# A change to a kernel

A Trainium2 kernel in raw Bass. Each change is traced through the code before it is run; then its result is given, and at the end why.

## The inputs

The reference program's inputs, by name, type and shape:

~~~text
x: float32 [8, 128, 128]
ctx_768: float32 [8, 128, 96]
mask_BxS_bf1: bool [8, 128]
mask_BxS2_bf1: bool [8, 128]
mask_BxS2_bk0: bool [8, 128]
L0_attn_Wq: float32 [128, 1024]
L0_attn_Wk: float32 [128, 1024]
L0_attn_Wv: float32 [128, 1024]
L0_attn_Wo: float32 [1024, 128]
L0_xattn_Wq: float32 [128, 512]
L0_xattn_Wk: float32 [96, 512]
L0_xattn_Wv: float32 [96, 512]
L0_xattn_Wout: float32 [512, 128]
L0_xattn_bout: float32 [128]
L0_ffn_router_w: float32 [8, 128]
L0_ffn_w1: float32 [8, 128, 512]
L0_ffn_b1: float32 [8, 512]
L0_ffn_w2: float32 [8, 512, 128]
L0_ffn_b2: float32 [8, 128]
L1_attn_Wq: float32 [16, 128, 64]
L1_attn_Wk: float32 [16, 128, 64]
L1_attn_Wv: float32 [16, 128, 64]
L1_attn_proj_w: float32 [128, 1024]
L1_attn_proj_b: float32 [128]
L1_xattn_Wq: float32 [128, 128]
L1_xattn_Wk: float32 [96, 128]
L1_xattn_Wv: float32 [96, 128]
L1_xattn_W_film_in: float32 [128, 256]
L1_xattn_b_film_in: float32 [256]
L1_xattn_W_film_out: float32 [128, 256]
L1_xattn_b_film_out: float32 [256]
L1_xattn_g_norm_in: float32 [128]
L1_xattn_b_norm_in: float32 [128]
L1_xattn_g_norm_out: float32 [128]
L1_xattn_b_norm_out: float32 [128]
L1_xattn_g_ffn: float32 [128]
L1_xattn_b_ffn: float32 [128]
L1_xattn_W1: float32 [128, 512]
L1_xattn_b1: float32 [512]
L1_xattn_W2: float32 [512, 128]
L1_xattn_b2: float32 [128]
L1_xattn_log_dt: float32 [128]
L1_xattn_A_re: float32 [128, 64]
L1_xattn_A_im: float32 [128, 64]
L1_xattn_C_re: float32 [128, 64]
L1_xattn_C_im: float32 [128, 64]
L1_xattn_D_skip: float32 [128]
L1_xattn_mod_gate: float32 []
L1_ffn_wqkv: float32 [2, 128, 1536]
L1_ffn_q_scale: float32 [2, 64]
L1_ffn_k_scale: float32 [2, 64]
L1_ffn_wo: float32 [2, 512, 128]
L1_ffn_ln_g: float32 [2, 128]
L1_ffn_ln_b: float32 [2, 128]
L1_ffn_w1: float32 [2, 128, 682]
L1_ffn_b1: float32 [2, 682]
L1_ffn_w2: float32 [2, 341, 128]
L1_ffn_b2: float32 [2, 128]
L2_attn_Wq: float32 [128, 128]
L2_attn_bq: float32 [128]
L2_attn_Wk: float32 [128, 128]
L2_attn_bk: float32 [128]
L2_attn_Wv: float32 [128, 128]
L2_attn_bv: float32 [128]
L2_attn_Wo: float32 [128, 128]
L2_attn_bo: float32 [128]
L2_attn_rel_k_emb: float32 [257, 8]
L2_attn_rel_v_emb: float32 [257, 8]
L2_xattn_Wq: float32 [128, 128]
L2_xattn_Wk: float32 [96, 128]
L2_xattn_Wv: float32 [96, 128]
L2_xattn_Wo: float32 [128, 128]
L2_ffn_gate_w: float32 [128, 8]
L2_ffn_w1: float32 [8, 128, 512]
L2_ffn_w2: float32 [8, 512, 128]
L3_attn_Wq_down: float32 [128, 1024]
L3_attn_Wk_down: float32 [128, 1024]
L3_attn_Wv_down: float32 [128, 1024]
L3_attn_Wq_up_c: float32 [64, 4]
L3_attn_Wq_up_e: float32 [64, 4]
L3_attn_Wk_up_c: float32 [64, 4]
L3_attn_Wk_up_e: float32 [64, 4]
L3_attn_Wv_up: float32 [64, 8]
L3_attn_Wc: float32 [128, 128]
L3_xattn_ln_x_g: float32 [96]
L3_xattn_ln_x_b: float32 [96]
L3_xattn_ln_l_g: float32 [128]
L3_xattn_ln_l_b: float32 [128]
L3_xattn_qn_g: float32 [64]
L3_xattn_kn_g: float32 [64]
L3_xattn_Wq: float32 [128, 128]
L3_xattn_Wkv: float32 [256, 96]
L3_xattn_Wlkv: float32 [256, 128]
L3_xattn_Wo: float32 [128, 128]
L3_xattn_bo: float32 [128]
L3_ffn_w_g: float32 [128, 8]
L3_ffn_c_fc: float32 [8, 128, 512]
L3_ffn_c_proj: float32 [8, 512, 128]
~~~

## The kernel

This version passes the check below. Parts that the changes do not touch are left out, as marked.

~~~python
import itertools
from contextlib import ExitStack
import numpy as np
import concourse.bass as bass
from concourse import mybir
LAYERS = (0, 1, 2, 3, 4, 5, 6, 7, 8, 9, 10, 11)
ALU = mybir.AluOpType
ACT = mybir.ActivationFunctionType
F32 = mybir.dt.float32
BF16 = mybir.dt.bfloat16
AX_X = mybir.AxisListType.X
ds = bass.ds
P = 128
B = 8
PAIRS = B // 2
D = 128
CTX = 96
BANK = 512
# ... lines 19 to 21 left out
    def __init__(self, sem, names, base=0):
        self.sem, self.names, self.now, self.base = sem, list(names), 0, base
        self.last_turn, self.left_out = None, []
        assert len(set(self.names)) == len(self.names)
    def leave_out(self, turn, names):
        self.last_turn, self.left_out = turn, [n for n in names if n in self.names]
    def turn(self):
        return len(self.names)
# ... lines 30 to 42 left out
    def at(self, name, it=0):
        place = self.names.index(name)
        if isinstance(it, int) and it == self.last_turn:
            place -= sum(n in self.left_out for n in self.names[:place])
        return (it + 1) * len(self.names) + (self.base + place + 1)
class Core:
    def __init__(self, nc, ctx):
        self.nc, self.ctx, self.counts = nc, ctx, {}
        self.ln_sem = {n: self.sem(f"ln_{n}") for n in ("dve", "pool", "pe", "act")}
        self.ln_passed = dict.fromkeys(self.ln_sem, 0)
    def sbuf(self, name, shape, dt=F32):
        return self.ctx.enter_context(self.nc.sbuf_tensor(name, shape, dt))
    def sem(self, name):
        return self.ctx.enter_context(self.nc.semaphore(name))
    def marks(self, name, names):
        return Marks(self.sem(name), names)
    def count(self, name):
        if name not in self.counts:
            self.counts[name] = Count(self.sem(name))
        self.counts[name].base = self.counts[name].raised
        return self.counts[name]
    def loop_marks(self, name, names, loops):
        count = self.count(name)
# ... lines 66 to 74 left out
    def load_table(self, func):
        self.nc.scalar.activation(self.unused[:, :], self.ones[:, 0:1], func)
# ... lines 77 to 81 left out
    def __init__(self, tensor):
        self.tensor, self.at = tensor, 0
    def take(self, *shape):
        n = int(np.prod(shape))
        ap = self.tensor[:, self.at:self.at + n]
        self.at += n
        assert self.at <= self.tensor.shape[1], self.at
        if len(shape) == 2:
            ap = ap.rearrange("p (a b) -> p a b", a=shape[0])
        if len(shape) == 3:
            ap = ap.rearrange("p (a b c) -> p a b c", a=shape[0], b=shape[1])
        return ap
def for_heads(bias, n=4):
    return bias.unsqueeze(1).broadcast_to([bias.shape[0], n, bias.shape[1]])
def layer_l0_xattn(core, tag, w):
    nc, ps, norm = core.nc, core.ps, NormInBlock(core)
    H, K = 8, 64
    CH = H * K // P
# ... lines 100 to 105 left out
    shift, prob = c.take(2, BANK), c.take(H, P)
# ... lines 107 to 110 left out
    half = lambda h: slice(h * BANK, h * BANK + BANK)
    (ones_set, x_out, biased, filled, emptied, scores, tops, shifted, turned, exped, valued, inverse, normed, added) = (
        core.count(n) for n in (
            "ones_set", "x_out", "x_biased", "bank_filled", "bank_emptied", "attn_scores", "attn_tops", "attn_shifted",
            "attn_turned", "attn_exped", "attn_valued", "attn_inverse", "attn_normed", "attn_added"))
    TURNS = range(-1, B + 2)
    first = [("k", 0, i) for i in range(CH)] + [("v", 0), ("q", 0, 0), ("q", 0, 1)]
# ... lines 118 to 126 left out
    with nc.Block(tag, no_gpsimd_drain=True) as block:
# ... lines 128 to 288 left out
class Count:
    def __init__(self, sem):
        self.sem, self.raised, self.base = sem, 0, 0
    def up(self, by=1):
        self.raised += by
        return by
    def at(self, n, by=1):
        return self.base + (n + 1) * by
class NormInBlock:
    EVENTS = ("stats", "aggr", "eps", "rstd", "xn", "turned")
    def __init__(self, core, src=None, out=None, earlier=None):
        self.core, self.nc = core, core.nc
        self.src, self.out = core.x if src is None else src, core.xn if out is None else out
        self.halves = 0 if earlier is None else earlier.halves + 2
        counts = [core.count(f"norm_{n}") for n in self.EVENTS] if earlier is None else earlier.counts
        self.counts = counts
        self.stats, self.aggr, self.eps, self.rstd, self.xn, self.turned = counts
    def batch(self, count, b):
        return count.at(self.halves * (B // 2) + b)
    def half(self, count, h):
        return count.at(self.halves + h)
    def dve_stats(self, dve, h):
        nc, core, half = self.nc, self.core, B // 2
# ... lines 312 to 321 left out
        core, half = self.core, B // 2
# ... lines 323 to 327 left out
    def dve(self, dve):
        for h in range(2):
            self.dve_stats(dve, h)
        for h in range(2):
            self.dve_xn(dve, h)
    def pool(self, pool, h):
        core, half = self.core, B // 2
        pool.wait_ge(self.eps.sem, self.half(self.eps, h))
        rows = slice(half * h, half * h + half)
        self.nc.gpsimd.tensor_tensor(core.ln_rstd[:, rows], core.ln_ve[:, rows], core.ln_half[:, rows], ALU.pow) \
            .then_inc(self.rstd.sem, self.rstd.up())
    def pe(self, pe, h, bank):
        for b in range(B // 2 * h, B // 2 * (h + 1)):
            pe.wait_ge(self.xn.sem, self.batch(self.xn, b))
            t = self.nc.tensor.transpose(self.core.ps[bank][:, b % 4 * P:(b % 4 + 1) * P], self.out[:, b, :],
                                         self.core.ident[:, :])
        t.then_inc(self.turned.sem, self.turned.up())
class SmallHeads:
    STEPS = 2 * B
    EVENTS = ("scores", "tops", "shifted", "turned", "exped", "valued", "outs", "back", "inverse", "normed",
              "turned_out", "outT", "projected", "added")
    def __init__(self, core, c, wo, more=None, o=None):
        self.core, self.nc, self.wo = core, core.nc, wo
# ... lines 351 to 356 left out
        self.prob = self.take_prob(c)
# ... lines 358 to 488 left out
    def act(self, act, scale):
        for p in range(self.STEPS + 3):
            if p < self.STEPS:
                self.act_exp(act, p, scale)
            if p % 2 == 0 and 0 <= (p - 4) // 2 < B:
                self.act_outT(act, (p - 4) // 2, 7)
            if p % 2 == 0 and 0 <= (p - 2) // 2 < B:
                self.act_outs(act, (p - 2) // 2)
def layer_l2_xattn(core, tag, w):
    nc, ps, norm = core.nc, core.ps, NormInBlock(core)
# ... lines 499 to 502 left out
    ones_set, keys_made, values_made, keys_out, keys_read, keys_out1, values_out, x_out, queries_made, queries_out = (
        core.count(n) for n in ("ones_set", "keys_made", "values_made", "keys_out", "keys_read",
                                                "keys_out1", "values_out", "x_out", "queries_made", "queries_out"))
    half = lambda h: slice(h * BANK, h * BANK + BANK)
    made = lambda bank: ps[bank][:, :].rearrange("p (b h d) -> p b h d", b=4, h=16)
    with nc.Block(tag, no_gpsimd_drain=True) as block:
        @block.gpsimd
        def _(pool):
            nc.gpsimd.memset(sm.vaug[:, :, :, 8:9], 1.0).then_inc(ones_set.sem, ones_set.up())
            for h in range(2):
                norm.pool(pool, h)
            pool.wait_ge(keys_read.sem, keys_read.at(0))
            for i in range(4):
                nc.gpsimd.tensor_scalar(sm.km[:, i, half(1)], keys, of_four[:, i:i + 1], None, ALU.mult) \
                    .then_inc(keys_out1.sem, keys_out1.up())
# ... lines 518 to 576 left out
def layer_l3_attn(core, tag, w):
    nc, ps, norm = core.nc, core.ps, NormInBlock(core)
    c = Carve(core.scratch)
    down = [w.take(8, P) for _ in range(3)]
# ... lines 581 to 586 left out
    (ones_set, eff_made, eff_out, x_out, made, rotated, k_summed, q_summed, keys_out, values_made, values_out) = (
        core.count(n) for n in ("ones_set", "eff_made", "eff_out", "x_out", "made", "rotated",
                                                "k_summed", "q_summed", "keys_out", "values_made", "values_out"))
    half = lambda h: slice(h * BANK, h * BANK + BANK)
    ORDER = (("k", eff_k[:, 0, :]), ("ks", eff_k[:, 1, :]), ("q", eff_q[:, 0, :]), ("qs", eff_q[:, 1, :]))
    with nc.Block(tag, no_gpsimd_drain=True) as block:
# ... lines 593 to 683 left out
class Link:
    def __init__(self, eng, chain):
        self.eng, self.chain, self.n = eng, chain, 0
    def __call__(self, *instructions):
        for ins in instructions:
            ins.then_inc(self.chain.sem, self.chain.up())
            self.n += 1
        self.eng.wait_ge(self.chain.sem, self.chain.at(self.n - 1))
def unit(m, name, n, it, units):
    return m.at(f"{name}{n % units}", it if n >= 0 else it - 1)
class Route:
    BANK_OF_SCORES = 7
    def __init__(self, core, tag, c, w):
        self.core, self.nc, self.tag = core, core.nc, tag
        self.wr, self.tri = w.take(8), w.take(P)
        self.gates, self.val, self.prob = c.take(8, B), c.take(B, 8), c.take(B, 8)
        self.spare, self.top, self.col, self.total = c.take(B, 16), c.take(B, 8), c.take(B), c.take(B)
        self.picks, self.before = [c.take(B, 8) for _ in range(2)], [c.take(B, 8) for _ in range(2)]
        self.chain, self.scored, self.shifted, self.exped, self.picked, self.counted, self.done = (
            core.count(f"route_{n}") for n in ("chain", "logits", "shifted", "exp", "picks", "counts", "by_token"))
    def scores(self, n=0):
        at = 64 * n
        return self.core.ps[self.BANK_OF_SCORES][:, at:at + 64]
    def by_batch(self, ap):
        return ap.rearrange("p (b e) -> p b e", e=8)
    def pe(self, pe):
        for b in range(B):
            mm = self.nc.tensor.matmul(self.scores()[:, b * 8:(b + 1) * 8], self.core.xnT[:, b * P:(b + 1) * P], self.wr,
                                       start=True, stop=True)
        mm.then_inc(self.scored.sem, self.scored.up())
    def pe_counts(self, pe):
        pass
    def act(self, act):
        act.wait_ge(self.shifted.sem, self.shifted.at(0))
        self.nc.scalar.activation(self.prob, self.prob, ACT.Exp).then_inc(self.exped.sem, self.exped.up())
    def dve_shift(self, dve, link):
        nc, scores = self.nc, self.by_batch(self.scores())
# ... lines 721 to 724 left out
    def dve(self, dve):
        nc, prob, pick = self.nc, self.prob, self.picks[0]
        link = Link(dve, self.chain)
        self.dve_shift(dve, link)
        dve.wait_ge(self.exped.sem, self.exped.at(0))
        link(nc.vector.tensor_reduce(self.col, prob, AX_X, ALU.add))
        link(nc.vector.reciprocal(self.col, self.col))
        link(nc.vector.tensor_tensor(prob, prob, over_experts(self.col), ALU.mult))
        pick_top(nc, link, prob, self.spare, self.top, pick, 2, -1.0)
        link(nc.vector.tensor_tensor(pick, pick, prob, ALU.mult))
        link(nc.vector.tensor_tensor(self.total, self.top[:, :, 0], self.top[:, :, 1], ALU.add))
# ... lines 736 to 744 stand in the diff
            self.nc.tensor.matmul(self.scores(k), self.tri, self.picks[k].rearrange("p b e -> p (b e)"),
                                  start=True, stop=False)
            mm = self.nc.tensor.matmul(self.scores(k), self.core.ones[:, :],
# ... lines 748 to 765 stand in the diff
            link(nc.vector.tensor_tensor(before[0][:, b, :], before[0][:, b - 1, :], first[:, b - 1, :], ALU.add))
        link(nc.vector.tensor_tensor(before[1][:, 0, :], before[0][:, B - 1, :], first[:, B - 1, :], ALU.add))
        for b in range(1, B):
            v = nc.vector.tensor_tensor(before[1][:, b, :], before[1][:, b - 1, :], second[:, b - 1, :], ALU.add)
# ... lines 770 to 782 stand in the diff
    E, HC = 8, 4
    UNITS, COUNTS_AT, ASIDE_AT = 2 * E, 2, 4
    UP_BANKS, Y_BANKS = (0, 1, 2, 3), (4, 5, 6)
    wa, wb = [c.take(HC * P) for _ in range(2)], [c.take(HC, D) for _ in range(2)]
    hT = [c.take(HC, BANK) for _ in range(2)]
    half = lambda h: slice(h * BANK, h * BANK + BANK)
    x_out, up_made, up_out, down_made, added = (core.count(n) for n in (
        "x_out", "expert_up", "expert_act", "expert_down", "expert_added"))
    loads = [core.count(f"expert_weights{s}") for s in range(2)]
    with nc.Block(tag, no_gpsimd_drain=True) as block:
        @block.sync
        def _(sp):
            for e in range(E):
                if e >= 2:
                    sp.wait_ge(down_made.sem, down_made.at(2 * (e - 2) + 1))
                load = loads[e % 2]
                sp.dma_start(wa[e % 2], w1[e]).then_inc(load.sem, load.up(16))
                sp.dma_start(wb[e % 2].rearrange("p c d -> p (c d)"), w2[e]).then_inc(load.sem, load.up(16))
        @block.gpsimd
        def _(pool):
            for h in range(2):
                norm.pool(pool, h)
            if other is not None:
                pool.wait_ge(norm.xn.sem, norm.batch(norm.xn, B - 1))
                for h in range(2):
                    other.pool(pool, h)
        @block.tensor
        def _(pe):
            def up(u):
                e, h = u // 2, u % 2
                if h == 0:
                    pe.wait_ge(loads[e % 2].sem, loads[e % 2].at(e // 2, 32))
                for i in range(HC):
                    if u > 0:
                        pe.wait_ge(up_out.sem, up_out.at((u - 1) * HC + i))
                    nc.tensor.matmul(ps[UP_BANKS[i]][:, :], wa[e % 2][:, i * P:(i + 1) * P], core.xnT[:, half(h)],
                                     start=True, stop=True).then_inc(up_made.sem, up_made.up())
            def down(u):
                e, h = u // 2, u % 2
                pe.wait_ge(up_out.sem, up_out.at(u * HC + HC - 1))
                if u >= 3:
                    pe.wait_ge(added.sem, added.at(u - 3))
                for t in range(4):
                    for i in range(HC):
                        mm = nc.tensor.matmul(ps[Y_BANKS[u % 3]][:, t * P:(t + 1) * P], hT[h][:, i, t * P:(t + 1) * P],
# ... lines 828 to 856 left out
        def _(dve):
# ... lines 858 to 863 left out
            for u in range(UNITS):
# ... lines 865 to 867 left out
                if u >= 2:
                    dve.wait_ge(added.sem, added.at(u - 2))
# ... lines 870 to 874 left out
                v.then_inc(added.sem, added.up())
def pe_logits(core, pe, tag, wr, done):
    pe.wait_ge(*core.w_loaded[tag])
    for b in range(B):
        mm = core.nc.tensor.matmul(core.ps[0][:, b * 8:(b + 1) * 8], core.xnT[:, b * P:(b + 1) * P], wr,
                                   start=True, stop=True)
    mm.then_inc(done.sem, done.up())
def over_experts(col):
    return col.unsqueeze(2).broadcast_to([P, B, 8])
def dve_softmax(core, dve, link, prob, col, logits_done, shifted, exp_done, done):
# ... lines 885 to 888 left out
    nc.vector.tensor_tensor(prob, logits, over_experts(col), ALU.subtract).then_inc(shifted.sem, shifted.up())
# ... lines 890 to 892 left out
    nc.vector.tensor_tensor(prob, prob, over_experts(col), ALU.mult).then_inc(done.sem, done.up())
    dve.wait_ge(done.sem, done.at(0))
# ... lines 895 to 899 left out
    link(m)
    link(nc.vector.memset(top[:, :, k:8], low))
    for b in range(B):
        m = nc.vector.match_replace(spare[:, b, :], top[:, b, :], spare[:, b, :], low)
    link(m)
    link(nc.vector.tensor_tensor(out, values, spare[:, :, 0:8], ALU.not_equal))
def layer_l2_ffn(core, tag, w, w1, w2):
    c = Carve(core.scratch)
# ... lines 908 to 915 stand in the diff
    CAP = int(P * 2.0 / E) + 1
    N = B * CAP
    PARTS = ((0, 3), (3, 6), (6, 8))
    c = Carve(core.scratch)
    wr, b1, b2, tri, order = w.take(E), w.take(E, HC), w.take(E), w.take(P), w.take(CAP)
    placed, scored = w.take(B, E, CAP), w.take(B, E, CAP)
    given = [w.take(B, P)[0:CAP * (last - first)] for first, last in PARTS]
    wa, wb = c.take(E, HC * P), c.take(E, HC, D)
    taken, yT = c.take(E, B, CAP), c.take(B, E, CAP)
    hT = [c.take(HC, N) for _ in range(2)]
    y = c.take(B, D)
    prob, col, mask, place = c.take(B, E), c.take(B), c.take(B, E), c.take(B, E)
    own, left, top = c.take(P)[0:64, :], c.take(P)[0:64, :], c.take(8)[0:64, :]
    UP_BANKS, DOWN_BANKS, TURN_BANK, OUT_BANKS = (0, 1, 2), (3, 4), 5, (6, 7)
    half = lambda h: slice(h * BANK, h * BANK + BANK)
    flat = lambda ap: ap.rearrange("p a b -> p (a b)")
    (chain, logits_done, shifted, exp_done, ready, turned, chosen, back, masked, counted, x_out, weights_loaded, found,
     weighed, gathered, copied, up, gelu, down, down_out, filled, emptied, spread, added) = (
        core.count(n) for n in (
            "route_chain", "route_logits", "route_shifted", "route_exp", "route_by_token", "route_by_expert",
            "route_chosen", "route_gates", "route_picks", "route_counts", "x_out", "rows_loaded", "attn_tops",
            "attn_shifted", "attn_scores", "qk_out", "attn_projected", "attn_exped", "attn_valued", "attn_outs",
            "bank_filled", "bank_emptied", "attn_turned", "attn_added"))
    turns = [("given", k, h) for k in range(3) for h in range(2)] + [("out", k, h) for k in range(3) for h in range(2)]
    at = {1: {0: turns[0], 1: turns[1]}, 2: {0: turns[2], 1: turns[3]}, 3: {0: turns[4], 1: turns[5]},
          5: {0: turns[6], 1: turns[7]}, 7: {0: turns[8], 1: turns[9]}, 9: {0: turns[10], 1: turns[11]}}
    spread_at = {6: 0, 8: 1, 10: 2}
    with nc.Block(tag, no_gpsimd_drain=True) as block:
        @block.sync
        def _(sp):
            for n in range(2):
                four = slice(4 * n, 4 * n + 4)
                sp.dma_start(wa[:, four, :], w1[four].rearrange("e p f -> p e f")) \
                    .then_inc(weights_loaded.sem, weights_loaded.up(16))
                sp.dma_start(wb[:, four].rearrange("p e c d -> p e (c d)"), w2[four].rearrange("e p f -> p e f")) \
                    .then_inc(weights_loaded.sem, weights_loaded.up(16))
        @block.gpsimd
        def _(pool):
            for h in range(2):
                norm.pool(pool, h)
            pool.wait_ge(weighed.sem, weighed.at(3))
            conv_kernels(core, pool, 2)
        @block.tensor
        def _(pe):
# ... lines 960 to 981 left out
            def turn(task):
                kind, k, h = task
# ... lines 984 to 986 left out
                first, last = PARTS[k]
# ... lines 988 to 1047 left out
        def _(dve):
# ... lines 1049 to 1067 left out
            spots = [a.rearrange("p b e c -> p (b e) c") for a in (placed, scored)]
# ... lines 1069 to 1078 left out
            def empty(task):
                kind, k, h = task
# ... lines 1081 to 1102 left out
def layer_l0_attn(core, tag, w):
    nc, ps, norm = core.nc, core.ps, NormInBlock(core)
    CH, K = 8, 64
    c = Carve(core.scratch)
    wqT, wo, wk, wvT = w.take(CH, P), w.take(CH, D), w.take(CH * P), w.take(CH, P)
    both = c.take(2 * CH, D)
    ek, ekT, us, gg, mm = c.take(CH, P), c.take(CH * P), c.take(CH * P), c.take(CH, D), c.take(D)
    top, tot, inv = c.take(2, CH), c.take(2, CH), c.take(2, CH)
    K_BANKS, T_BANKS, U_BANKS, G_BANKS = (0, 1), (2, 3), (4, 5), (6, 7)
    half = lambda h: slice(h * BANK, h * BANK + BANK)
# ... lines 1113 to 1115 left out
     sums_act, heads_made, inverse, scaled, joined, joined_out, projected, added) = (
        core.count(n) for n in (
            "x_out", "keys_out1", "keys_out", "keys_made", "attn_tops", "attn_exped", "attn_turned", "qk_out",
            "exped_left", "queries_made", "queries_out", "attn_shifted", "attn_scores", "attn_inverse", "attn_normed",
            "attn_valued", "attn_outs", "attn_projected", "attn_added"))
    with nc.Block(tag, no_gpsimd_drain=True) as block:
        @block.gpsimd
        def _(pool):
            for h in range(2):
                norm.pool(pool, h)
            conv_kernels(core, pool, 0)
# ... lines 1127 to 1265 left out
def layer_l1_attn(core, tag, w):
    nc, ps, norm = core.nc, core.ps, NormInBlock(core)
    H, K, UNITS, STEPS = 16, 64, B // 2, 2 * B
# ... lines 1269 to 1275 left out
    shift, prob = c.take(2, BANK), c.take(8, P)
# ... lines 1277 to 1280 left out
    tokens = lambda ap: ap.rearrange("p (b t) -> p b t", b=2)
    rows = lambda n: slice(K * n, K * n + K)
    half = lambda h: slice(h * BANK, h * BANK + BANK)
    (ones_set, x_out, filled, emptied, stored, loaded0, loaded1, scores, tops, shifted, turned, exped, valued, inverse,
     normed, added) = (
        core.count(n) for n in (
            "ones_set", "x_out", "bank_filled", "bank_emptied", "v_stored", "v_loaded0", "v_loaded1",
            "attn_scores", "attn_tops", "attn_shifted", "attn_turned", "attn_exped", "attn_valued", "attn_inverse",
            "attn_normed", "attn_added"))
# ... lines 1290 to 1302 left out
    with nc.Block(tag, no_gpsimd_drain=True) as block:
# ... lines 1304 to 1329 left out
        def _(pe):
# ... lines 1331 to 1336 left out
            def project(u, m):
# ... lines 1338 to 1342 left out
                else:
                    weight, first = (wq, 4 * (m - 4)) if m < 8 else (wk, 4 * (m - 8))
# ... lines 1345 to 1353 left out
            for n in TURNS:
# ... lines 1355 to 1363 left out
                if 0 <= n + 1 < STEPS:
                    u, first = (n + 1) // 4, (n + 1) % 4 * 4
# ... lines 1366 to 1494 left out
    def __init__(self, core, out):
        super().__init__(core, out=out)
        self.first, self.chained = core.count("norm_first"), core.count("chained")
    def pool(self, pool, h):
        core, tt, rows = self.core, self.nc.gpsimd.tensor_tensor, slice(B // 2 * h, B // 2 * (h + 1))
# ... lines 1500 to 1502 left out
        link = Link(pool, self.chained)
# ... lines 1504 to 1509 left out
def layer_l3_xattn(core, tag, w):
    nc, ps = core.nc, core.ps
    H, K, STEPS = 2, 64, B // 2
# ... lines 1513 to 1521 left out
    shift, prob = c.take(2, BANK), c.take(8, P).rearrange("p (h n) t -> p h n t", h=2)
# ... lines 1523 to 1997 left out
def layer_l1_ffn(core, tag, w):
    nc, ps = core.nc, core.ps
    DEPTH, HID, H, K, HF = 2, 341, 8, 64, D // 2
    WIDTHS = [P, P, HID - 2 * P]
    CHUNKS = len(WIDTHS)
# ... lines 2003 to 2005 left out
    GATED_BANKS, DOWN_BANK = (((0, 1), (2, 3), (0, 1)), ((2, 3), (6, 7), (2, 3))), (5, 1)
# ... lines 2007 to 2207 left out
            def down(d, h):
                pe.wait_ge(gated.sem, gated.at(chunk_at(d, h, CHUNKS - 1)))
                for t in range(4):
                    for i, m in enumerate(WIDTHS):
                        mm = nc.tensor.matmul(ps[DOWN_BANK[h]][:, t * P:(t + 1) * P], hT[h][0:m, i, t * P:(t + 1) * P],
                                              w2[d][0:m, i, :], start=(i == 0), stop=(i == CHUNKS - 1))
                mm.then_inc(down_made.sem, down_made.up())
# ... lines 2215 to 2391 left out
            def add(d, g):
                dve.wait_ge(projected.sem, projected.at(g))
                if d > 0:
                    dve.wait_ge(joined.sem, joined.at(2 * (d - 1) + g % 8 // 4))
                nc.vector.tensor_tensor(res[:, g % 8, :], res[:, g % 8, :], ps[O_BANKS[1]][:, Y_AT:Y_AT + D], ALU.add) \
                    .then_inc(added.sem, added.up())
# ... lines 2398 to 2492 left out
SSM = 64
TAPS = 16
SEGMENTS = P // TAPS
# ... lines 2496 to 2527 left out
def conv_kernels(core, pool, part):
    nc, s = core.nc, core.ssm
    N, R, S = SSM, TAPS, SEGMENTS
# ... lines 2531 to 2534 left out
    wa = c.take(S, 2 * N)
# ... lines 2536 to 2582 left out
class StateSpace:
    def __init__(self, core):
# ... lines 2585 to 2594 left out
def top_attention(core, tag, c, spare, toe, wq, wk, wv, film, film_bias, gate, g_in, b_in, u, scale_out, shift_out):
    nc, ps, norm = core.nc, core.ps, NormInBlock(core)
    H, K, TOP = 4, 32, 32
# ... lines 2598 to 2621 left out
        def _(sp):
            sp.dma_start(core.conv_dram.ap(), core.conv_kp).then_inc(taps.sem, 16)
            sp.wait_ge(taps.sem, taps.base + 16)
            CHN = 16
            for n in range(D // CHN):
                src = bass.AP(tensor=core.conv_dram.ap().tensor, offset=n * CHN * 2 * P,
                              ap=[[1, P], [2 * P, CHN], [1, P]])
                sp.dma_start(toe[:, n * CHN:(n + 1) * CHN, :], src).then_inc(rows.sem, 16)
# ... lines 2630 to 2836 left out
def state_space_out(core, tag, c, toe, u, scale_out, shift_out, w1, w2, b1, b2, gf, bf, g_out, b_out):
    nc, ps = core.nc, core.ps
    GROUPS, HC = D // 16, 4
    mid = NormInBlock(core, c.take(B, D), core.xn)
    y = mid.src
    last = NormInBlock(core, u, core.xn, earlier=mid)
    turns = c.take(2 * 4, P)
    hT = [toe[:, 16 * n:16 * n + 16, :].rearrange("p (i a) t -> p i (a t)", i=HC) for n in range(2)]
# ... lines 2845 to 2851 left out
    with nc.Block(tag, no_gpsimd_drain=True) as block:
# ... lines 2853 to 2922 left out
        def _(dve):
# ... lines 2924 to 2938 left out
            for h in range(2):
# ... lines 2940 to 2942 left out
                nc.vector.tensor_tensor(part, part, ps[4 + h][:, :], ALU.add).then_inc(summed.sem, summed.up())
                dve.wait_ge(summed.sem, summed.at(h))
# ... lines 2945 to 2947 left out
                dve.wait_ge(last.xn.sem, last.batch(last.xn, B // 2 * h + B // 2 - 1))
# ... lines 2949 to 2951 left out
                nc.vector.tensor_tensor(core.x[:, in_half(h), :], core.x[:, in_half(h), :], part, ALU.add) \
                    .then_inc(added.sem, added.up())
def layer_l1_xattn(core, tag, w):
# ... lines 2955 to 2957 left out
    w1, w2, b1, b2, gf, bf = w.take(4 * P), w.take(4, D), w.take(4), w.take(D), w.take(1), w.take(1)
# ... lines 2959 to 2965 left out
def wide(*parts):
    out = []
    for a in parts:
        a = np.asarray(a)
        a = a.reshape(a.shape[0], -1)
        out.append(np.pad(a, ((0, P - a.shape[0]), (0, 0))))
    return np.ascontiguousarray(np.concatenate(out, 1))
def rows(a):
    a = np.asarray(a)
    return a.reshape(-1, P, a.shape[-1]).transpose(1, 0, 2).reshape(P, -1)
def lay_weights(i):
    g = {k: np.asarray(v) for k, v in i.items()}
    every = lambda a: np.broadcast_to(a[None], (P, a.shape[0]))
    lay = {}
    lay["l0_xattn"] = wide(g["L0_xattn_Wq"], g["L0_xattn_Wk"], g["L0_xattn_Wv"],
                           rows(g["L0_xattn_Wout"]), every(g["L0_xattn_bout"]))
    of_four = (np.arange(P)[:, None] % 32 // 8 == np.arange(4)[None, :]).astype(np.float32)
# ... lines 2983 to 2989 stand in the diff
    heads = lambda a: a.transpose(1, 0, 2).reshape(D, 16 * 64)
    proj = g["L1_attn_proj_w"].T.reshape(16, 64, D).transpose(1, 0, 2)
    lay["l1_attn"] = wide(*[heads(g[f"L1_attn_W{n}"]) for n in "qkv"], np.concatenate([proj, proj]),
                          g["L1_attn_proj_b"][:, None])
    twice = lambda a: np.concatenate([a, a])[:, None]
    lkv = g["L3_xattn_Wlkv"].T
    lay["l3_xattn"] = wide(g["L3_xattn_Wq"].T, lkv, g["L3_xattn_Wkv"].T, g["L3_xattn_Wo"].T, every(g["L3_xattn_bo"]),
                           *[g[f"L3_xattn_ln_{n}"][:, None] for n in ("x_g", "x_b", "l_g", "l_b")],
                           twice(g["L3_xattn_qn_g"]), twice(g["L3_xattn_kn_g"]))
    parts = [*xpos_tables(), np.eye(P, k=1, dtype=np.float32)]
# ... lines 3000 to 3019 left out
    placed = np.where(of_four > 0, g[n + "bq"][:, None], 0).astype(np.float32)
# ... lines 3021 to 3060 left out
def build(nc, x_in, ctx_in, ctxk_in, masks_in, text_in, ssm_in, out, weights, experts):
    names = [LAYER_NAMES[n] for n in LAYERS]
    with ExitStack() as ctx:
# ... lines 3064 to 3077 left out
        core.text_bytes = core.sbuf("text_bytes", [P, B], mybir.dt.uint8)
        core.scratch = core.sbuf("scratch", [P, SCRATCH])
        wbuf = [core.sbuf(f"weights{n}", [P, WEIGHTS]) for n in range(2)]
        core.conv_kp = core.sbuf("conv_kernels_sb", [P, 2 * P])[:, :]
        core.ssm = StateSpace(core)
        core.unused = core.sbuf("unused", [P, 1])
        core.ln_half = core.sbuf("ln_half", [P, B])
        core.ident_bf, core.causal_bf = core.sbuf("ident_bf", [P, P], BF16), core.sbuf("causal_bf", [P, P], BF16)
        core.band_bf = core.sbuf("band_bf", [P, P], BF16)
        core.ones_bf = core.sbuf("ones_bf", [P, P], BF16)
        core.key_bias, core.lat_key_bias = core.sbuf("key_bias", [P, B * P], BF16), core.sbuf("lat_bias", [P, B, 2 * P], BF16)
        core.ps = [ctx.enter_context(nc.psum_tensor(f"bank{n}", [P, BANK], F32)) for n in range(8)]
# ... lines 3090 to 3101 stand in the diff
            eng.dma_start(wbuf[n % 2][:, 0:width], weights[name]).then_inc(buffer_loaded[n % 2], 16)
        with nc.Block("start", no_gpsimd_drain=True) as block:
            @block.sync
            def _(sp):
                sp.dma_start(core.ssm.inputs, ssm_in).then_inc(core.ssm.loaded, 16)
                sp.dma_start(wbuf[0][:, 0:FIRST], weights[names[0]][:, 0:FIRST]).then_inc(core.first_loaded, 16)
                sp.dma_start(core.x[:, :, :], x_in.rearrange("b s d -> s b d")).then_inc(core.x_loaded, 16)
                sp.dma_start(wbuf[0][:, FIRST:first_width], weights[names[0]][:, FIRST:]).then_inc(buffer_loaded[0], 16)
                sp.dma_start(core.ctxT[:CTX, :], ctx_in).then_inc(core.inputs_loaded, 16)
                sp.dma_start(core.mask_bytes[:, :], masks_in.broadcast_to([P, 2 * B * P])) \
# ... lines 3112 to 3117 stand in the diff
            @block.vector
            def _(dve):
# ... lines 3120 to 3125 stand in the diff
                nc.gpsimd.memset(core.ident_bf[:, :], 0.0).then_inc(constants, 1)
                nc.gpsimd.memset(core.causal_bf[:, :], 0.0).then_inc(constants, 1)
                nc.gpsimd.memset(core.band_bf[:, :], 0.0).then_inc(constants, 1)
                pool.wait_ge(constants, 3)
                nc.gpsimd.affine_select(out=core.ident_bf[:, :], in_=core.ident_bf[:, :], compare_op=ALU.not_equal,
                                        fill=1.0, base=0, pattern=[[-1, P]], channel_multiplier=1)
                nc.gpsimd.affine_select(out=core.causal_bf[:, :], in_=core.causal_bf[:, :], compare_op=ALU.is_ge,
                                        fill=-FAR, base=0, pattern=[[-1, P]], channel_multiplier=1)
                nc.gpsimd.affine_select(out=core.band_bf[:, :], in_=core.band_bf[:, :], compare_op=ALU.is_ge,
                                        fill=-FAR, base=0, pattern=[[-1, P]], channel_multiplier=1) \
                    .then_inc(constants, 1)
                pool.wait_ge(constants, 4)
                nc.gpsimd.affine_select(out=core.band_bf[:, :], in_=core.band_bf[:, :], compare_op=ALU.is_ge,
                                        fill=-FAR, base=64, pattern=[[1, P]], channel_multiplier=-1)
                nc.gpsimd.memset(core.ident[:, :], 0.0).then_inc(prepared, 1)
# ... lines 3141 to 3153 left out
        with nc.Block("finish", no_gpsimd_drain=True) as block:
            @block.sync
            def _(sp):
                sp.dma_start(out.rearrange("b s d -> s b d"), core.x[:, :, :]).then_inc(stored, 16)
                sp.wait_ge(stored, 16)
# ... lines 3159 to 3163 left out
def kernel(**inputs):
# ... lines 3165 to 3175 left out
    lay = lay_weights(g)
# ... lines 3177 to 3189 left out
~~~

## The check

Each version is built for the chip and then run in the instruction-level simulator with its race detector on. The run must end, and the outputs must be finite and agree with the reference within bounds. A version can fail by a data race, a semaphore race, a deadlock, NaN or inf, wrong values, a read of memory that it has not written, or a refusal by the build. The simulator fills memory that was never written with NaN and refuses most reads of bytes that still belong to an earlier tile.

## Change 1, to the kernel above

~~~diff
--- before.py
+++ after.py
@@ -736,9 +736,21 @@
         link(nc.vector.reciprocal(self.total, self.total))
         nc.vector.tensor_tensor(self.gates.rearrange("p e b -> p b e"), pick, over_experts(self.total), ALU.mult) \
             .then_inc(self.done.sem, self.done.up())
-class RouteWithCapacity(Route):
+class RouteToPlaces(Route):
     CAP = int(2 * 1.25 * B * P // 8)
     CAP += CAP % 2
+    FIRST, LAST = 2, 7
+    ROWS = (LAST - FIRST) * CAP
+    def __init__(self, core, tag, c, w):
+        super().__init__(core, tag, c, w)
+        n = self.LAST - self.FIRST
+        self.first_row, self.unread = w.take(2 * B, n), w.take(2 * B)
+        self.both = c.take(2 * B, 8)
+        self.picks = [self.both[:, B * k:B * k + B, :] for k in range(2)]
+        self.spots, self.row, self.given = c.take(2 * B, n), c.take(2 * B), c.take(2 * B)
+        self.placed, self.sourced = core.count("route_chosen"), core.count("route_gates")
+    def by_choice(self, ap):
+        return ap.rearrange("p (k e) -> p k e", e=8)
     def pe_counts(self, pe):
         pe.wait_ge(self.picked.sem, self.picked.at(0))
         for k in range(2):
@@ -748,18 +760,14 @@
                                        self.before[k].rearrange("p b e -> p (b e)"), start=False, stop=True)
         mm.then_inc(self.counted.sem, self.counted.up())
     def dve(self, dve):
-        nc, val, prob, before = self.nc, self.val, self.prob, self.before
+        nc, val, prob, before, both = self.nc, self.val, self.prob, self.before, self.both
         first, second = self.picks
+        some = slice(self.FIRST, self.LAST)
         link = Link(dve, self.chain)
         self.dve_shift(dve, link)
         link(nc.vector.tensor_copy(val, self.by_batch(self.scores())))
         pick_top(nc, link, val, self.spare, self.top, second, 2, -3.0e38)
         pick_top(nc, link, val, self.spare, self.top, first, 1, -3.0e38)
-        dve.wait_ge(self.exped.sem, self.exped.at(0))
-        link(nc.vector.tensor_tensor(prob, prob, second, ALU.mult))
-        link(nc.vector.tensor_reduce(self.total, prob, AX_X, ALU.add))
-        link(nc.vector.reciprocal(self.total, self.total))
-        link(nc.vector.tensor_tensor(prob, prob, over_experts(self.total), ALU.mult))
         link(nc.vector.tensor_tensor(second, second, first, ALU.subtract))
         link(nc.vector.memset(before[0][:, 0, :], 0.0))
         for b in range(1, B):
@@ -770,13 +778,33 @@
             if b < B - 1:
                 link(v)
         v.then_inc(self.picked.sem, self.picked.up())
+        dve.wait_ge(self.exped.sem, self.exped.at(0))
+        link(nc.vector.tensor_tensor(val, first, second, ALU.add))
+        link(nc.vector.tensor_tensor(prob, prob, val, ALU.mult))
+        link(nc.vector.tensor_reduce(self.total, prob, AX_X, ALU.add))
+        link(nc.vector.reciprocal(self.total, self.total))
+        link(nc.vector.tensor_tensor(prob, prob, over_experts(self.total), ALU.mult))
         dve.wait_ge(self.counted.sem, self.counted.at(0))
+        counts = self.by_choice(self.core.ps[self.BANK_OF_SCORES][:, 0:2 * B * 8])
+        link(nc.vector.scalar_tensor_tensor(out=both, in0=counts, scalar=self.CAP + 0.5, in1=both, op0=ALU.is_lt,
+                                            op1=ALU.mult))
+        link(nc.vector.tensor_tensor(self.spots, counts[:, :, some], self.first_row, ALU.add))
+        link(nc.vector.tensor_tensor(self.spots, self.spots, both[:, :, some], ALU.mult))
+        link(nc.vector.tensor_reduce(self.row, self.spots, AX_X, ALU.add))
+        link(nc.vector.tensor_tensor(self.row, self.row, self.unread, ALU.add))
+        nc.vector.tensor_copy(self.core.places[:, :], self.row).then_inc(self.placed.sem, self.placed.up())
+        link(nc.vector.tensor_tensor(val, first, second, ALU.add))
+        nc.vector.tensor_tensor(self.gates.rearrange("p e b -> p b e"), val, prob, ALU.mult) \
+            .then_inc(self.done.sem, self.done.up())
+    def dve_sources(self, dve):
+        nc, both = self.nc, self.both
+        some = slice(self.FIRST, self.LAST)
+        link = Link(dve, self.chain)
+        link(nc.vector.tensor_scalar(self.core.sources[:, :], self.row, self.ROWS - 1.0, None, ALU.min))
         for k in range(2):
-            link(nc.vector.scalar_tensor_tensor(out=self.picks[k], in0=self.by_batch(self.scores(k)),
-                                                scalar=self.CAP + 0.5, in1=self.picks[k], op0=ALU.is_lt, op1=ALU.mult))
-        link(nc.vector.tensor_tensor(first, first, second, ALU.add))
-        nc.vector.tensor_tensor(self.gates.rearrange("p e b -> p b e"), first, prob, ALU.mult) \
-            .then_inc(self.done.sem, self.done.up())
+            link(nc.vector.tensor_tensor(self.spots[:, B * k:B * k + B, :], self.picks[k][:, :, some],
+                                         self.prob[:, :, some], ALU.mult))
+        nc.vector.tensor_reduce(self.given, self.spots, AX_X, ALU.add).then_inc(self.sourced.sem, self.sourced.up())
 def mixture(core, tag, c, w1, w2, act_func, route, aside=None):
     nc, ps, x, norm = core.nc, core.ps, core.x, NormInBlock(core)
     other = None if aside is None else NormInBlock(core, aside, aside, earlier=norm)
@@ -908,8 +936,202 @@
     mixture(core, tag, c, w1, w2, ACT.Gelu_apprx_tanh, Route(core, tag, c, w),
             aside=core.ctxk)
 def layer_l3_ffn(core, tag, w, w1, w2):
+    nc, ps, x, norm = core.nc, core.ps, core.x, NormInBlock(core)
+    E, HC = 8, 4
     c = Carve(core.scratch)
-    mixture(core, tag, c, w1, w2, ACT.Gelu, RouteWithCapacity(core, tag, c, w))
+    route = RouteToPlaces(core, tag, c, w)
+    CAP, FIRST, LAST, ROWS = route.CAP, route.FIRST, route.LAST, route.ROWS
+    TILES = -(-ROWS // P)
+    dense = lambda experts: [(e, h) for e in experts for h in range(2)]
+    jobs = dense(range(FIRST)) + [(e, None) for e in range(FIRST, LAST)] + dense(range(LAST, E))
+    A, Z = 2 * FIRST, 2 * FIRST + LAST - FIRST
+    COUNTS_AT = 1
+    UP_BANKS, Y_BANKS, TURN_BANK = (0, 1, 2, 3), (4, 5, 6), 7
+    wa, wb = c.take(E, HC * P), c.take(E, HC, D)
+    hT = [c.take(HC, BANK) for _ in range(2)]
+    taken, takenT = c.take(TILES, D), c.take(TILES * P)
+    made, back = [c.take(3, D) for _ in range(2)], c.take(2 * B, D)
+    half = lambda h: slice(h * BANK, h * BANK + BANK)
+    flat = lambda ap: ap.rearrange("p a b -> p (a b)")
+    groups = [slice(g, min(g + 4, TILES)) for g in range(0, TILES, 4)]
+    x_out, up_made, up_out, down_made, added, filled, emptied = (core.count(n) for n in (
+        "x_out", "expert_up", "expert_act", "expert_down", "expert_added", "bank_filled", "bank_emptied"))
+    loads = [core.count(f"expert_weights{n}") for n in range(2)] + [core.count("rows_loaded")]
+    load_of = lambda e: loads[min(e, 2)]
+    put, stored = core.count("rows_put"), core.count("rows_stored")
+    fetched = [core.count(f"rows_fetched{g}") for g in range(4)]
+    returned = [core.count(f"rows_returned{g}") for g in range(4)]
+    N = lambda j: BANK if jobs[j][1] is not None else CAP
+    with nc.Block(tag, no_gpsimd_drain=True) as block:
+        @block.sync
+        def _(sp):
+            for e in range(2):
+                sp.dma_start(wa[:, e, :], w1[e]).then_inc(loads[e].sem, loads[e].up(16))
+                sp.dma_start(flat(wb[:, e]), w2[e]).then_inc(loads[e].sem, loads[e].up(16))
+            for rest in (slice(2, 5), slice(5, 8)):
+                sp.dma_start(wa[:, rest, :], w1[rest].rearrange("e p f -> p e f")) \
+                    .then_inc(loads[2].sem, loads[2].up(16))
+                sp.dma_start(wb[:, rest].rearrange("p e c d -> p e (c d)"), w2[rest].rearrange("e p f -> p e f")) \
+                    .then_inc(loads[2].sem, loads[2].up(16))
+            sp.wait_ge(put.sem, put.at(2 * B - 1, 16))
+            for g, tiles in enumerate(groups):
+                sp.dma_start(taken[:, tiles, :], core.taken_dram[tiles.start * P:tiles.stop * P, :]
+                             .rearrange("(t p) d -> p t d", p=P)).then_inc(fetched[g].sem, fetched[g].up(16))
+            for j in range(A, Z):
+                s = j - A
+                sp.wait_ge(added.sem, added.at(j))
+                sp.dma_start(core.made_dram[s * CAP:s * CAP + 2 * P, :].rearrange("(t p) d -> p t d", p=P),
+                             made[s % 2][:, 0:2, :]).then_inc(stored.sem, stored.up(16))
+                sp.dma_start(core.made_dram[s * CAP + 2 * P:s * CAP + CAP, :], made[s % 2][0:CAP - 2 * P, 2, :]) \
+                    .then_inc(stored.sem, stored.up(16))
+        @block.gpsimd
+        def _(pool):
+            for h in range(2):
+                norm.pool(pool, h)
+            pool.wait_ge(core.taken_cleared, 16)
+            pool.wait_ge(norm.xn.sem, norm.batch(norm.xn, B - 1))
+            pool.wait_ge(route.placed.sem, route.placed.at(0))
+            for b in range(B):
+                for k in range(2):
+                    n = B * k + b
+                    nc.gpsimd.indirect_dma_start(core.taken_dram, bass.IndirectOffsetOnAxis(core.places[:, n:n + 1], 0),
+                                                 core.xn[:, b, :], None).then_inc(put.sem, put.up(16))
+            pool.wait_ge(route.sourced.sem, route.sourced.at(0))
+            pool.wait_ge(stored.sem, stored.at(2 * (LAST - FIRST) - 1, 16))
+            for b in range(B):
+                for k in range(2):
+                    n = B * k + b
+                    nc.gpsimd.indirect_dma_start(back[:, n, :], None, core.made_dram,
+                                                 bass.IndirectOffsetOnAxis(core.sources[:, n:n + 1], 0)) \
+                        .then_inc(returned[b // 2].sem, returned[b // 2].up(16))
+        @block.tensor
+        def _(pe):
+            def up(j):
+                e, h = jobs[j]
+                pe.wait_ge(load_of(e).sem, load_of(e).at(0, 32) if e < 2 else load_of(e).at(0, 64))
+                tokens = takenT[:, (e - FIRST) * CAP:(e - FIRST) * CAP + CAP] if h is None else core.xnT[:, half(h)]
+                for i in range(HC):
+                    if j > 0:
+                        pe.wait_ge(up_out.sem, up_out.at((j - 1) * HC + i))
+                    nc.tensor.matmul(ps[UP_BANKS[i]][:, 0:N(j)], wa[:, e, i * P:(i + 1) * P], tokens,
+                                     start=True, stop=True).then_inc(up_made.sem, up_made.up())
+            def down(j):
+                e, h = jobs[j]
+                pe.wait_ge(up_out.sem, up_out.at(j * HC + HC - 1))
+                if j >= 3:
+                    pe.wait_ge(added.sem, added.at(j - 3))
+                for t in range(0, N(j), P):
+                    n = min(P, N(j) - t)
+                    for i in range(HC):
+                        mm = nc.tensor.matmul(ps[Y_BANKS[j % 3]][0:n, t:t + P], hT[j % 2][:, i, t:t + n], wb[:, e, i, :],
+                                              start=(i == 0), stop=(i == HC - 1))
+                mm.then_inc(down_made.sem, down_made.up())
+            def turn(g):
+                pe.wait_ge(fetched[g].sem, fetched[g].at(0, 16))
+                if g == 0:
+                    pe.wait_ge(route.done.sem, route.done.at(0))
+                else:
+                    pe.wait_ge(emptied.sem, emptied.at(g - 1))
+                for t in range(groups[g].start, groups[g].stop):
+                    m = nc.tensor.transpose(ps[TURN_BANK][:, t % 4 * P:(t % 4 + 1) * P], taken[:, t, :], core.ident[:, :])
+                m.then_inc(filled.sem, filled.up())
+            for h in range(2):
+                norm.pe(pe, h, Y_BANKS[h])
+            pe.wait_ge(*core.w_loaded[tag])
+            pe.wait_ge(x_out.sem, x_out.at(1))
+            route.pe(pe)
+            for j in range(A):
+                up(j)
+                if j == COUNTS_AT:
+                    route.pe_counts(pe)
+                if j > 0:
+                    down(j - 1)
+            down(A - 1)
+            turn(0)
+            for j in range(A, len(jobs) + 1):
+                if j < Z:
+                    pe.wait_ge(emptied.sem, emptied.at(min(j - A, 3)))
+                if j < len(jobs):
+                    up(j)
+                if j - A < 3:
+                    turn(j - A + 1)
+                if j > A:
+                    down(j - 1)
+        @block.scalar
+        def _(act):
+            core.load_table(ACT.Exp)
+            act.wait_ge(norm.turned.sem, norm.half(norm.turned, 0))
+            nc.scalar.copy(core.xnT[:, half(0)], ps[Y_BANKS[0]][:, :]).then_inc(x_out.sem, x_out.up())
+            route.act(act)
+            core.load_table(ACT.Gelu)
+            for j in range(len(jobs)):
+                if j >= 2:
+                    act.wait_ge(down_made.sem, down_made.at(j - 2))
+                for i in range(HC):
+                    act.wait_ge(up_made.sem, up_made.at(j * HC + i))
+                    nc.scalar.activation(hT[j % 2][:, i, 0:N(j)], ps[UP_BANKS[i]][:, 0:N(j)], ACT.Gelu) \
+                        .then_inc(up_out.sem, up_out.up())
+        @block.vector
+        def _(dve):
+            def add(j):
+                e, h = jobs[j]
+                dve.wait_ge(down_made.sem, down_made.at(j))
+                bank = ps[Y_BANKS[j % 3]]
+                if h is None:
+                    s = j - A
+                    if s >= 2:
+                        dve.wait_ge(stored.sem, stored.at(2 * (s - 2) + 1, 16))
+                    n = CAP - 2 * P
+                    nc.vector.tensor_copy(flat(made[s % 2][:, 0:2, :]), bank[:, 0:2 * P])
+                    v = nc.vector.tensor_copy(made[s % 2][0:n, 2, :], bank[0:n, 2 * P:3 * P])
+                else:
+                    if j >= 2 and jobs[j - 2][1] is not None:
+                        dve.wait_ge(added.sem, added.at(j - 2))
+                    for t in range(4):
+                        b = 4 * h + t
+                        v = nc.vector.scalar_tensor_tensor(
+                            out=x[:, b, :], in0=bank[:, t * P:(t + 1) * P], scalar=route.gates[:, e, b:b + 1],
+                            in1=x[:, b, :], op0=ALU.mult, op1=ALU.add)
+                v.then_inc(added.sem, added.up())
+            def empty(g):
+                dve.wait_ge(filled.sem, filled.at(g))
+                n = (groups[g].stop - groups[g].start) * P
+                nc.vector.tensor_copy(takenT[:, 4 * P * g:4 * P * g + n], ps[TURN_BANK][:, 0:n]) \
+                    .then_inc(emptied.sem, emptied.up())
+            def take_back(g):
+                dve.wait_ge(returned[g].sem, returned[g].at(0, 64))
+                for k in range(2):
+                    if k == 1:
+                        dve.wait_ge(summed.sem, summed.at(g))
+                    for b in (2 * g, 2 * g + 1):
+                        n = B * k + b
+                        v = nc.vector.scalar_tensor_tensor(out=x[:, b, :], in0=back[:, n, :],
+                                                           scalar=route.given[:, n:n + 1], in1=x[:, b, :],
+                                                           op0=ALU.mult, op1=ALU.add)
+                    if k == 0:
+                        v.then_inc(summed.sem, summed.up())
+            summed = core.count("rows_summed")
+            norm.dve(dve)
+            dve.wait_ge(norm.turned.sem, norm.half(norm.turned, 1))
+            dve.wait_ge(x_out.sem, x_out.at(0))
+            nc.vector.tensor_copy(core.xnT[:, half(1)], ps[Y_BANKS[1]][:, :]).then_inc(x_out.sem, x_out.up())
+            route.dve(dve)
+            dve.wait_ge(route.done.sem, route.done.at(0))
+            for j in range(A):
+                add(j)
+            route.dve_sources(dve)
+            for g in range(3):
+                empty(g)
+            for j in range(A, Z):
+                add(j)
+                if j == A:
+                    empty(3)
+            for j in range(Z, len(jobs)):
+                add(j)
+            dve.wait_ge(added.sem, added.at(len(jobs) - 1))
+            dve.wait_ge(route.sourced.sem, route.sourced.at(0))
+            for g in range(4):
+                take_back(g)
 def layer_l0_ffn(core, tag, w, w1, w2):
     nc, ps, norm = core.nc, core.ps, NormInBlock(core)
     E, HC = 8, 4
@@ -2983,7 +3205,10 @@
     lay["l2_xattn"] = wide(*[g[f"L2_xattn_W{n}"] for n in "qkvo"], of_four)
     lay["l2_ffn"] = wide(g["L2_ffn_gate_w"])
     tri = np.triu(np.ones((P, P), np.float32))
-    lay["l3_ffn"] = wide(g["L3_ffn_w_g"], tri)
+    cap, first, last = RouteToPlaces.CAP, RouteToPlaces.FIRST, RouteToPlaces.LAST
+    unread = RouteToPlaces.ROWS + np.arange(2 * B)[None, :] * P + np.arange(P)[:, None]
+    first_row = (np.arange(last - first) * cap - 1)[None, None, :] - unread[:, :, None]
+    lay["l3_ffn"] = wide(g["L3_ffn_w_g"], tri, first_row.astype(np.float32), unread.astype(np.float32))
     lay["l0_ffn"] = wide(g["L0_ffn_router_w"].T, g["L0_ffn_b1"].reshape(8, 4, P).transpose(2, 0, 1),
                          g["L0_ffn_b2"].T, tri, np.broadcast_to(np.arange(1, 34, dtype=np.float32), (P, 33)))
     lay["l0_attn"] = wide(rows(g["L0_attn_Wq"].T), rows(g["L0_attn_Wo"]), g["L0_attn_Wk"], rows(g["L0_attn_Wv"].T))
@@ -3090,12 +3315,18 @@
         buffer_loaded = [core.sem(f"weights{n}_loaded") for n in range(2)]
         core.w_loaded = {name: (buffer_loaded[n % 2], 16 * (n // 2 + 1)) for n, name in enumerate(names)}
         core.conv_dram = nc.dram_tensor("conv_kernels", (P, 2 * P), F32, kind="Internal")
+        core.taken_dram = nc.dram_tensor("rows_of_tokens", (RouteToPlaces.ROWS + 2 * B * P, D), F32, kind="Internal").ap()
+        core.made_dram = nc.dram_tensor("rows_of_experts", (RouteToPlaces.ROWS, D), F32, kind="Internal").ap()
+        core.places = core.sbuf("places", [P, 2 * B], mybir.dt.uint32)
+        core.sources = core.sbuf("sources", [P, 2 * B], mybir.dt.uint32)
+        core.zeros = core.sbuf("zeros", [P, D])
+        core.taken_cleared = core.sem("rows_cleared")
         core.v_dram = nc.dram_tensor("values", (2, P, 16 * 64), F32, kind="Internal")
         core.first_loaded, core.x_loaded, core.inputs_loaded = (
             core.sem(n) for n in ("first_weights_loaded", "x_loaded", "inputs_loaded"))
         prepared, stored = core.sem("constants_ready"), core.sem("out_stored")
         FIRST, first_width = 2 * 8 * P, weights[names[0]].shape[1]
-        constants = core.sem("bf_constants_cleared")
+        constants, zeros_made = core.sem("bf_constants_cleared"), core.sem("zeros_made")
         def load_weights(eng, n):
             name = names[n]
             width = weights[name].shape[1]
@@ -3112,6 +3343,10 @@
                     .then_inc(core.inputs_loaded, 16)
                 sp.dma_start(core.text_bytes[:, :], text_in).then_inc(core.inputs_loaded, 16)
                 sp.dma_start(core.ctxk[:, :, :], ctxk_in.rearrange("b s d -> s b d")).then_inc(core.inputs_loaded, 16)
+                sp.wait_ge(zeros_made, 1)
+                n = -(-RouteToPlaces.ROWS // P)
+                sp.dma_start(core.taken_dram[0:n * P, :].rearrange("(t p) d -> p t d", p=P),
+                             core.zeros[:, :].unsqueeze(1).broadcast_to([P, n, D])).then_inc(core.taken_cleared, 16)
             @block.scalar
             def _(act):
                 conv_angles_act(core, act)
@@ -3120,6 +3355,7 @@
                 conv_angles_dve(core, dve)
             @block.gpsimd
             def _(pool):
+                nc.gpsimd.memset(core.zeros[:, :], 0.0).then_inc(zeros_made, 1)
                 nc.gpsimd.memset(core.ln_half[:, :], -0.5)
                 nc.gpsimd.memset(core.ones_bf[:, :], 1.0)
                 nc.gpsimd.memset(core.lat_key_bias[:, :, P:], 0.0)
~~~

### Trace

1. Hunks in order.
 - `RouteWithCapacity` becomes `RouteToPlaces`: a joined `both`, plus `spots`, `row`, `given`, `first_row`, `unread`; the counts `placed` and `sourced`.
 - Its `dve` moves the softmax steps after `picked`, writes `core.places`, and adds `dve_sources`.
 - `layer_l3_ffn` gets its own block: banks 0-3 up, 4-6 down, 7 turn; DRAM `taken_dram`, `made_dram`; counts `put`, `stored`, `fetched[g]`, `returned[g]`, `summed`.
 - `lay_weights` appends two tables.
 - `build` adds two DRAM tensors, `places`, `sources`, `zeros`, two semaphores, a memset and a clearing DMA.

2. Numbers. CAP = int(2·1.25·8·128/8) = 320, n = 5, ROWS = 1600, TILES = 13, and the groups are tiles 0-3, 4-7, 8-11 and 12. A = 4, Z = 9, with 11 jobs. `taken_dram` has 1600+2048 = 3648 rows.

3. Do places stay unique and in bounds? `unread` = 1600+128n+p, at most 3647. With `tri` upper and transposed by the matmul, counts are inclusive, 1 upward. A kept pick gives count + 320s − 1 − unread, plus unread, so row 320s+count−1, at most 1599. A dropped or dense pick keeps its own unread row. The table order in `wide` (8, 128, 80, 16) matches `wr`, `tri`, `first_row`, `unread`. No two writes share a row, which answers the Trainium skill's DMA page on repeated scatter indices.

4. Is every fetched row written? The fetch reads rows 0..1663. The clear writes n = 13 tiles, the same rows, from `zeros` after `sp.wait_ge(zeros_made, 1)`. The pool waits `taken_cleared` 16 before it scatters, and SP waits `put.at(15, 16)` = base+256, the total of all 16 scatters, before it fetches. Both waits are full totals.

5. Route arithmetic. `both` is [P,16,8]; counts is bank 7 columns 0:128, viewed [P,16,8]. `scalar_tensor_tensor` has one PSUM input, and so has the `spots` add. PE reads of `picks` finish before `both` is overwritten, because of `counted`. `val` is overwritten only after the linked `pick_top` calls have read it. Capped `val` times normalised `prob` gives the old gates. `places` is copied from the linked `row`, and `placed` rises on that copy. Values hold.

6. DVE reads `first_row` without waiting for the weights itself. PE waits `core.w_loaded[tag]` before `route.pe`, and DVE has waited on `counted`, which comes later on PE. Ordered.

7. Bank 7: `turn(0)` waits `route.done`, raised after the linked reads of counts; `turn(g)` waits `emptied.at(g-1)`. Banks 4 and 5 are used by the norm transposes; `x_out.at(1)` covers both copies. `down(j)` for j ≥ 3 waits `added.at(j-3)`. For CAP the third piece has n = 64, writing partitions 0:64, columns 256:384; DVE reads exactly `bank[0:n, 2P:3P]`.

8. takenT extents: job 4 reads 0..319 after emptied(0) covers 512; job 5 reads up to 639 after 1024; job 6 up to 959 after 1536; jobs 7 and 8 reach 1599 after 1664. All are covered.

9. Deadlock? PE runs up(4), turn(1), up(5), turn(2), down(4), up(6), turn(3), down(5). DVE runs empty(0), empty(1), empty(2), add(4), empty(3), add(5). up(5) needs ACT job 4, which needs down_made(2), already raised. turn(3) needs emptied(2), raised without add(4). up(7) needs ACT job 6, which needs down_made(4), issued. Counts need `picked`, raised before DVE waits `exped`. No cycle.

10. `made` slots: two buffers, five jobs. SP, per s:
 `sp.wait_ge(added.sem, added.at(j))`, then two DMAs each `.then_inc(stored.sem, stored.up(16))`.
 DVE, before rewriting slot s%2: `dve.wait_ge(stored.sem, stored.at(2 * (s - 2) + 1, 16))`.
 For s = 2 the threshold is base + 32. Can anything but the two s = 0 stores supply it?

11. Unrolled: DVE finishes add(4), so SP issues s=0 stores a0 and a1. DVE goes on through empty(3) and add(5) with no wait on `stored`, raising added(5). SP passes `added.at(5)` and issues b0 and b1 without waiting for a0 or a1. Now 64 increments may be in flight on one semaphore when DVE, at job 6, waits for 32. Each DMA raises in parts, and the Trainium skill's DMA page says completion is not FIFO per issuing engine, and gives this very arithmetic: with two DMAs in flight on one semaphore, a later one's early completions can fill the count. b1 covers 64 partitions and b0 128, so a mix of 16 from a0, 15 from a1 and 1 from b0 passes.

12. Does another line close it? `down(6)` waits up_out and added(3); neither depends on the stores. Pool waits `stored.at(9, 16)` = base+160, but later. SP waits only `added`. Nothing orders b0 and b1 behind DVE's wait, since added(5) precedes that wait. Then `tensor_copy` into `made[0]` may overlap a store still reading it. s = 3 (threshold 64, with s = 2 stores possible) and s = 4 (96) repeat it.

13. Contrast within the diff: `fetched[g]` and `returned[g]` have separate semaphores and full waits (16; four gathers, 64), and `loads[2]` waits for all 64. Only `stored` is waited at a partial total.

14. Gather side: `sources` = min(row, 1599); rows 0..1599 of `made_dram` are written by 256+64 rows per s. A dropped pick reads finite row 1599 with `given` 0. `sources` is linked before `sourced`. The slices of `back` that `take_back(g)` reads are fully written before `returned[g]` reaches 64.

15. `x` updates: j = 2, 3 wait added(0), added(1). Job 9 follows waits on down_made(7), which needed added(4), after jobs 2 and 3. `take_back` waits the last `added`, and its second pass `summed.at(g)`. Ordered.

16. Space: route 896, weights 8192, hT 4096, taken pair 3328, made 768, back 2048 make 19328 floats. SCRATCH and the SBUF total stand in lines left out; the semaphore total too. How the detector bounds a scatter is not stated.

17. Weighing. Values, bounds and progress hold. The one opening is the `stored` wait, which increments of later stores can meet. It is an ordering fault present in the structure of every run, and is met as a semaphore fault before the overwrite of `made` it would permit. The forecast is a semaphore race; the remaining doubt is whether stores from one queue are taken as completing in order.

Verdict before the run: it fails with a semaphore race (chance of passing: 36 in 100).

### Result

The version failed with a data race.

~~~text
RaceCondition: Single-core race (core 0)
READ(scratch) without proper synchronization with prior op WRITE(scratch) which is DVE instruction #1975, but this READ is only synchronized with DVE instructions through #1965.
Prior Instruction I-14813 : DVE TensorTensor wait:S[route_chain]>=30 out=[dt.float32@scratch_set+784:[[25088, 128], [1, 40]]] in=[dt.float32@scratch_set+658:[[25088, 128], [8, 8], [1, 5]], dt.float32@scratch_set+130:[[25088, 128], [8, 8], [1, 5]]] op=AluOpType.mult  update:S[route_chain]++1
Current Instruction I-14817 : DVE TensorReduce wait:S[route_chain]>=32 out=[dt.float32@scratch_set+880:[[25088, 128], [1, 16]]] in=[dt.float32@scratch_set+784:[[25088, 128], [5, 16], [1, 5]]] op=AluOpType.add axis=AxisListType.X  update:S[route_gates]++1
~~~

## Trying a fix

The message names two DVE instructions of `dve_sources`: I-14813 writes `spots` for `k` = 0, and I-14817 reduces `spots` into `given`. `dve_sources` builds a new `Link`, whose `n` restarts at 0, while `dve` has already raised `route_chain` many times above the same base. Its three links wait for base+1, base+2 and base+3. The printed waits, 30 and 32, give base 29, so every one is met by old increments and orders nothing after #1965. A repair must carry `n` on, so `dve` keeps its `Link` and `dve_sources` reuses it. Steps 10 to 12 hold as well: nothing orders later stores behind either the partial wait on `stored` or the increments it counts. SP must wait for the earlier stores before issuing the next pair, which needs no new semaphore.

~~~diff
--- before.py
+++ after.py
@@ -764,5 +764,5 @@
         first, second = self.picks
         some = slice(self.FIRST, self.LAST)
-        link = Link(dve, self.chain)
+        link = self.link = Link(dve, self.chain)
         self.dve_shift(dve, link)
         link(nc.vector.tensor_copy(val, self.by_batch(self.scores())))
@@ -800,5 +800,5 @@
         nc, both = self.nc, self.both
         some = slice(self.FIRST, self.LAST)
-        link = Link(dve, self.chain)
+        link = self.link
         link(nc.vector.tensor_scalar(self.core.sources[:, :], self.row, self.ROWS - 1.0, None, ALU.min))
         for k in range(2):
@@ -980,4 +980,6 @@
             for j in range(A, Z):
                 s = j - A
+                if s > 0:
+                    sp.wait_ge(stored.sem, stored.at(2 * s - 1, 16))
                 sp.wait_ge(added.sem, added.at(j))
                 sp.dma_start(core.made_dram[s * CAP:s * CAP + 2 * P, :].rearrange("(t p) d -> p t d", p=P),
~~~

With one `Link`, each wait in `dve_sources` equals the total raised so far, so the reduce follows both products. SP now waits for base+32s before the stores of `s`, making later increments follow those that DVE counts. Those waits depend only on stores already issued, so no cycle arises, and no semaphore or space is added. The remaining risk is a hidden fault in the gathers, the values, or how the detector bounds indirect accesses. A pass is more likely than not. Chance of passing: 77 in 100.

The patched version passed the check.

The pass confirms that one shared `Link` removes the reported race, and that the extra SP wait does not deadlock; the patched version was not run on a chip. Both parts cure by ordering, but the `stored` hunk was not tested alone. It gives up the overlap between one expert's stores and the next expert's. "SP must wait" is too strong: one semaphore per slot of `made` would also do. "A repair must carry `n` on" is too strong as well: a separate count, on its own semaphore, for the links of `dve_sources` would also do.

## Why change 1 failed

The deciding rule is that queue order alone does not order a same-engine read after a write; it comes from the message and the Trainium skill's VectorE page. Before the change, each printed `dve` of a route used one link, whose `n` grew with the count.

Harm on a chip is possible. The page measured stale reads without a semaphore, but one intervening DVE op removes them, and one lies between the reported pair. That op is the product for `k` = 1, which the reduce also reads: no DVE op lies between these two, and the wait for 32 is met by old increments, so this read is exposed.

The trace in hindsight. Step 14 went wrong: "`sources` is linked before `sourced`". It took a call of `link` for a wait that covers the instruction. No step opened `Link` or computed a threshold for `dve_sources`, although step 1 listed that method. `self.n` set to 0, beside `at` returning `self.base + (n + 1) * by`, would have shown it.

Step 17 called the `stored` wait "The one opening", which is false: the link fault is another, and comes earlier on DVE, since `route.dve_sources(dve)` precedes every `add(j)` that waits on `stored`. Steps 10 and 11 hold. The increments of the s = 1 stores, which the s = 2 wait does not count, were ordered neither after that wait nor after the increments it counts. In the patched version they come after the counted ones. No run had the link mended and this wait left as it was, so no message tests it.

To carry over. When code makes a new wait helper on a semaphore that may already have been raised above the helper's base, compute the helper's first threshold and compare it with what has already been raised.
